# A change to a kernel

A Trainium2 kernel in raw Bass. Each change is traced through the code before it is run; then its result is given, and at the end why.

## The inputs

From the reference program:

~~~python
kernel_name = 'mk_flamingo_gated_d1_seqx_r4_7e499d'
~~~

The reference program's inputs, by name, type and shape:

~~~text
x: float32 [16, 128, 512]
ctx_2048: float32 [16, 128, 512]
g_xattn: float32 [1]
g_ffn: float32 [1]
L0_xattn_gamma: float32 []
L0_ffn_down_w: float32 [512, 256]
L0_ffn_down_b: float32 [256]
L0_ffn_up_w: float32 [256, 512]
L0_ffn_up_b: float32 [512]
L0_ffn_router_w: float32 [512, 8]
L0_ffn_router_b: float32 [8]
L0_ffn_shared_w1: float32 [256, 256]
L0_ffn_shared_b1: float32 [256]
L0_ffn_shared_w2: float32 [256, 256]
L0_ffn_shared_b2: float32 [256]
L0_ffn_core_w: float32 [512, 512]
L0_ffn_core_b: float32 [512]
L0_ffn_e0_w1: float32 [256, 256]
L0_ffn_e0_b1: float32 [256]
L0_ffn_e0_w2: float32 [256, 256]
L0_ffn_e0_b2: float32 [256]
L0_ffn_e1_w1: float32 [256, 512]
L0_ffn_e1_b1: float32 [512]
L0_ffn_e1_w2: float32 [512, 256]
L0_ffn_e1_b2: float32 [256]
L0_ffn_e2_w1: float32 [256, 768]
L0_ffn_e2_b1: float32 [768]
L0_ffn_e2_w2: float32 [768, 256]
L0_ffn_e2_b2: float32 [256]
L0_ffn_e3_w1: float32 [256, 1024]
L0_ffn_e3_b1: float32 [1024]
L0_ffn_e3_w2: float32 [1024, 256]
L0_ffn_e3_b2: float32 [256]
L0_ffn_e4_w1: float32 [256, 256]
L0_ffn_e4_b1: float32 [256]
L0_ffn_e4_w2: float32 [256, 256]
L0_ffn_e4_b2: float32 [256]
L0_ffn_e5_w1: float32 [256, 512]
L0_ffn_e5_b1: float32 [512]
L0_ffn_e5_w2: float32 [512, 256]
L0_ffn_e5_b2: float32 [256]
L0_ffn_e6_w1: float32 [256, 768]
L0_ffn_e6_b1: float32 [768]
L0_ffn_e6_w2: float32 [768, 256]
L0_ffn_e6_b2: float32 [256]
L0_ffn_e7_w1: float32 [256, 1024]
L0_ffn_e7_b1: float32 [1024]
L0_ffn_e7_w2: float32 [1024, 256]
L0_ffn_e7_b2: float32 [256]
~~~

## The kernel

This version passes the check below. Parts that the changes do not touch are left out, as marked.

~~~python
from contextlib import ExitStack
import numpy as np
import concourse.bass as bass
from concourse import mybir
F32 = mybir.dt.float32
F16 = mybir.dt.float16
U32 = mybir.dt.uint32
ALU = mybir.AluOpType
ACT = mybir.ActivationFunctionType
AX = mybir.AxisListType
P = 128
B, D, L = 16, 128, 512
NH, DH = 8, 16
QUADS = NH // 2
LB = L // P
SCALE = DH ** -0.5
EPS = 1e-5
HID = [256, 512, 768, 1024, 256, 512, 768, 1024]
E = len(HID)
LAT = 256
NT = sum(HID) // P
COST_LAMBDA = 1e-7
TILES = [h // P for h in HID] + [LAT // P]
FIRST = [sum(TILES[:e]) for e in range(E + 1)]
NTS = sum(TILES)
C_W1 = 0
C_W2 = C_W1 + NTS * LAT
C_DOWN = C_W2 + NTS * LAT
C_CORE = C_DOWN + LB * LAT
C_UP = C_CORE + LB * L
NCOL = C_UP + 2 * L
WCH = NCOL // B
R_ZERO = 127
R_MAX = 127
K_ID, K_M1, K_M2, K_ME, K_MO, K_PH, K_IOTA, K_COST, K_E = 0, 128, 256, 384, 385, 386, 388, 396, 428
NCONST = 460
class Tally:
    def __init__(self, sem, step=1):
        self.sem, self.step, self.value, self.at = sem, step, 0, {}
    def plan(self, *key, n=1):
        self.value += self.step * n
        self.at[key] = self.value
class Clock:
    def __init__(self, eng, period, setup, apart=False):
        self.eng, self.turn, self.period, self.setup = eng, None, period, setup
        self.apart = apart
    def wait(self, tally, *key, apart=False):
        if key not in tally.at:
            assert self.turn is None and key[0] < 0
            return
        v = tally.at[key]
        if self.turn is not None:
            later = (key[0] + self.period,) + key[1:]
            v = v + self.turn * (tally.at[later] - v)
            if apart or self.apart:
                v = self.eng.to_reg(v)
                self.eng.wait_ge(self.setup.sem, self.setup.value)
        self.eng.wait_ge(tally.sem, v)
    def index(self, n):
        return n if self.turn is None else n + self.turn * self.period
def pack(inputs):
    f = lambda a: np.asarray(a)
    kt = lambda w: f(w).reshape(-1, P, f(w).shape[1]).transpose(1, 0, 2)
    g = lambda n: inputs["L0_ffn_" + n]
    experts = [f"e{e}_" for e in range(E)] + ["shared_"]
    w1 = [kt(g(n + "w1")).reshape(P, 2, -1, P).transpose(0, 2, 1, 3).reshape(P, -1) for n in experts]
    w2 = [kt(g(n + "w2")).reshape(P, -1) for n in experts]
    rest = [kt(g(n)).reshape(P, -1) for n in ("down_w", "core_w", "up_w")]
    wall = np.ascontiguousarray(np.concatenate(w1 + w2 + rest, 1))
    col = lambda n: f(g(n)).reshape(-1, P).T
    bcol = np.ascontiguousarray(np.concatenate(
        [col(n + "b1") for n in experts] + [col("down_b")], 1))
    b2 = np.zeros((P, LAT), np.float32)
    for e in range(E):
        b2[e] = f(g(f"e{e}_b2"))
    b2[E] = f(g("shared_b2"))
    rw = np.zeros((P, LB, 32), np.float32)
    rw[:, :, :E] = kt(g("router_w"))
    return wall, bcol, b2, rw
def constants():
    c = np.zeros((P, NCONST), np.float32)
    c[:, K_ID:K_ID + P] = np.eye(P)
    for q in range(4):
        c[32 * q:32 * q + E, K_M1:K_M1 + E] = 1 - np.eye(E)
    c[0:E, K_M2:K_M2 + E] = 1
    c[E, K_M2 + E] = 0.1
    even = (np.arange(P) % 32) < DH
    c[:, K_ME], c[:, K_MO] = even, ~even
    c[:, K_PH] = -0.5
    c[:, K_IOTA:K_IOTA + E] = np.arange(E)
    c[:, K_COST:K_COST + 4 * E] = np.tile(np.float32(COST_LAMBDA) * np.array([2 * LAT * h for h in HID], np.float32), 4)
    c[:, K_E:K_E + 4 * E] = np.e
    return c
def program(nc, x, ctx_kv, gx, gf, gamma, wall, bcol, b2, rw, rb, upb, coreb, const, ones, out):
    att = nc.dram_tensor("att_scratch", [B, P, L], F32, kind="Internal").ap()
    sq = nc.dram_tensor("q_scratch", [B, 2, P, L], F16, kind="Internal").ap()
    sk = nc.dram_tensor("k_scratch", [B, 2, P, L], F16, kind="Internal").ap()
    sd = nc.dram_tensor("den_scratch", [B, 2, NH, L], F32, kind="Internal").ap()
    with ExitStack() as whole:
        ps = lambda n, s, c: c.enter_context(nc.psum_tensor(n, s, F32))
        sb = lambda n, s, d=F32, c=whole: c.enter_context(nc.sbuf_tensor(n, s, d))
        sem = lambda n: whole.enter_context(nc.semaphore(n))
        keep = {
            "cst": sb("cst", [P, NCONST]), "whi": sb("whi", [P, NCOL], F16), "wlo": sb("wlo", [P, NCOL], F16),
            "gate": sb("gate", [P, 6]),
            "X": sb("X", [P, G4, L]), "XA": sb("XA", [P, G4, L]), "u": sb("u", [P, G4, L]),
        }
        with ExitStack() as c:
            parts_a, ends = attention(nc, c, keep, sb, ps, sem, x, ctx_kv, gx, gf, gamma, wall, const, ones, att, sq, sk, sd)
        with ExitStack() as c:
            parts_b = ffn(nc, c, keep, sb, ps, sem, ends, x, att, bcol, b2, rw, rb, upb, coreb, out)
            block = c.enter_context(nc.Block())
            def both(name):
                def run(eng):
                    tail, rest = parts_b[name](eng)
                    parts_a[name](eng, tail)
                    rest()
                return run
            block.sync(both("sync"))
            block.tensor(both("tensor"))
            block.scalar(both("scalar"))
            block.vector(both("vector"))
            block.gpsimd(both("gpsimd"))
def attention(nc, c, keep, sb, ps, sem, x, ctx_kv, gx, gf, gamma, wall, const, ones, att, sq, sk, sd):
    cst, whi, wlo, gate = keep["cst"], keep["whi"], keep["wlo"], keep["gate"]
    ident = cst[:, K_ID:K_ID + P]
    A = lambda n, s, d=F32: sb(n, s, d, c)
    X, XA, u = keep["X"], keep["XA"], keep["u"]
    xt = [X[:, i, :] for i in range(2)]
    ct = [X[:, 2 + i, :] for i in range(2)]
    wst = [v[:, :, :].rearrange("p t q -> p (t q)")[:, 0:WCH] for v in (XA, u)]
    stacks = lambda i: [A(f"{n}{i}", [P, 2, QUADS, L], F16) for n in ("QS", "KS")] + [A(f"VT{i}", [P, LB, 2, QUADS, 32])]
    pair = [stacks(0)]
    qhl = [A(f"qhl{i}", [P, 2, L], F16) for i in range(2)]
    khl = [A(f"khl{i}", [P, 2, L], F16) for i in range(2)]
    qf, stats = A("qf", [P, L]), A("stats", [P, 6])
    pair.append(stacks(1))
    QS, KS, VT = zip(*pair)
    mx = A("mx", [P, 32])
    mrow = A("mrow", [16, P], F16)
    Pb = [A(f"P{i}", [P, L]) for i in range(8)]
    mv = [A(f"mv{i}", [P, 2]) for i in range(2)]
    ln = [A(f"ln{i}", [P, 4]) for i in range(2)]
    U = [A(f"U{g}", [P, L]) for g in range(2)]
    tn = A("tn", [P, L])
    cme = A("cme", [P, 2])
    dc, rc = A("dc", [P, NH * L // P]), A("rc", [P, NH * L // P])
    rd = A("rd", [P, L])
    ao = [A(f"ao{i}", [P, L]) for i in range(2)]
    nat = [ps(f"nat{i}", [P, 2, L], c) for i in range(2)]
    ring = [ps(f"ring{i}", [P, L], c) for i in range(3)]
    pv = ps("pv", [P, L], c)
    T = lambda n, step=1: Tally(sem(n), step)
    t_cst, t_gates, t_one, t_vt, t_gate = T("a_cst", 16), T("a_gates", 16), T("a_ones", 16), T("a_vt"), T("a_gate")
    t_set = [T(f"a_set{i}") for i in range(2)]
    t_x, t_c, t_wl = ([T(f"{n}_in{i}", 16) for i in range(2)] for n in ("x", "ctx", "w"))
    t_sq, t_sk = T("q_out", 16), T("k_out", 16)
    t_stk = [T(f"stack_in{g}", 16) for g in range(2)]
    t_m = [T(f"max_row_in{g}", 16) for g in range(2)]
    t_ds, t_dc, t_rs, t_rb = T("den_out", 16), T("den_in", 16), T("recip_out", 16), T("recip_in", 16)
    t_st = T("att_out", 16)
    t_nat, t_ring, t_pv = T("pe_nat"), T("pe_ring"), T("pe_pv")
    t_use, t_ev = T("act_ring"), T("act_evac")
    t_wh = T("act_whi")
    t_max, t_dve, t_pool = T("dve_max"), T("dve_small"), T("pool")
    t_cst.plan("all")
    STEPS, BEHIND = 8, 8
    def pe_jobs(w):
        jobs = []
        for s in range(STEPS):
            t, n = divmod(STEPS * w + s - BEHIND, STEPS)
            for half in range(2):
                if w < B:
                    jobs.append(("nat", w, 2 * s + half))
                if 0 <= t < B:
                    jobs += [("st", t, n, 2 * half), ("st", t, n, 2 * half + 1)]
            t, n = divmod(STEPS * w + s - BEHIND - 1, STEPS)
            if 0 <= t < B:
                jobs.append(("pv", t, n))
            if s == 0 and 1 <= w <= B:
                jobs.append(("m", w - 1, 1))
            if s == 1 and w < B:
                jobs += [("vt", w, 0), ("vt", w, 1)]
            if s == 5 and w < B:
                jobs.append(("m", w, 0))
        return jobs
    WINDOWS = range(B + 2)
    ring_keys = []
    for w in WINDOWS:
        for kind, *key in pe_jobs(w):
            if kind == "nat":
                t_nat.plan(*key); t_max.plan(*key)
            elif kind == "pv":
                t_pv.plan(*key)
                if key[1] % 4 == 3:
                    t_ev.plan(key[0], key[1] // 4)
            else:
                k = (key[0], kind, *key[1:])
                ring_keys.append(k)
                t_ring.plan(*k); t_use.plan(*k)
    place = {k: n for n, k in enumerate(ring_keys)}
    def dve_small(w):
        return ([(w + 1, "stats"), (w + 1, "aggr")] if w + 1 < B else []) + \
               ([(w - 2, "recip")] if w >= 2 else [])
    def pool_jobs(w):
        jobs = []
        if w + 1 < B:
            keys, queries = ("kh", "kl"), ("negm", "veps", "rstd", "rs", "qf", "qh", "ql")
            jobs += [(w + 1, n) for n in (queries + keys if w < 0 else keys + queries)]
        if w >= 2:
            jobs += [(w - 2, n) for n in ("na", "nb", "num")]
        if 0 <= w < B:
            jobs += [(w, "wlo")]
        if w >= 2:
            jobs += [(w - 2, "att")]
        return jobs
    for w in range(-1, B + 2):
        for k in dve_small(w):
            t_dve.plan(*k)
        for k in pool_jobs(w):
            t_pool.plan(*k)
        if w + 1 < B:
            for t_ in (t_x[(w + 1) % 2], t_c[(w + 1) % 2], t_sq, t_sk):
                t_.plan(w + 1)
            for g in range(2):
                t_stk[g].plan(w + 1, n=6)
        if 0 <= w < B:
            t_wl[w % 2].plan(w)
            t_wh.plan(w)
            for g in range(2):
                t_m[g].plan(w)
        if w >= 2:
            t_ds.plan(w - 2, n=2)
            t_rb.plan(w - 2)
            for t_ in (t_dc, t_rs, t_st):
                t_.plan(w - 2)
    def over_windows(eng, body, tail, apart=False):
        ck = Clock(eng, 2, t_cst, apart)
        for w in range(-1, 4):
            body(ck, w)
        with eng.Fori(0, (B - 6) // 2) as turn:
            ck.turn = turn
            body(ck, 4)
            body(ck, 5)
        ck.turn = None
        for w in range(B - 2, B + 2):
            tail.get(w, lambda: None)()
            body(ck, w)
    def sync(sp, tail):
        def stack(ck, b, g, side):
            scr, dst, parts, stored = ((sq, QS[b % 2], (0, 1, 0), t_sq), (sk, KS[b % 2], (0, 0, 1), t_sk))[side]
            ck.wait(stored, b)
            ck.wait(t_ring, b - 2, "st", 4 * g + 3, 3)
            if b < 2:
                sp.wait_ge(t_set[b].sem, 2)
            for n, part in enumerate(parts):
                src = scr[ck.index(b), part].rearrange("(j g d) q -> g d j q", g=2, d=DH)[g]
                sp.dma_start(dst[DH * n:DH * n + DH, g, :, :], src).then_inc(t_stk[g].sem, 16)
        def row_of_ones(i):
            sp.wait_ge(t_set[i].sem, 2)
            sp.dma_start(KS[i][R_MAX:R_MAX + 1, :, :, :].rearrange("o g j q -> o (g j q)"), ones).then_inc(t_one.sem, 16)
        def load_x(ck, b):
            ck.wait(t_pool, b - 2, "qf")
            sp.dma_start(xt[b % 2], x[ck.index(b)]).then_inc(t_x[b % 2].sem, 16)
        def load_ctx(ck, b):
            ck.wait(t_pool, b - 2, "kl")
            ck.wait(t_ring, b - 2, "vt", 1)
            sp.dma_start(ct[b % 2], ctx_kv[ck.index(b)]).then_inc(t_c[b % 2].sem, 16)
        def load_weights(ck, n):
            ck.wait(t_pool, n - 2, "wlo")
            sp.dma_start(wst[n % 2], wall[:, bass.ds(ck.index(n) * WCH, WCH)]).then_inc(t_wl[n % 2].sem, 16)
        def body(ck, w):
            b, t = w + 1, w - 2
            if w < 0:
                load_x(ck, 0)
                sp.dma_start(cst[:, :], const).then_inc(t_cst.sem, 16)
                load_ctx(ck, 0)
                for dst, src in ((gate[:, 0:1], gx.partition_broadcast(P)),
                                 (gate[:, 1:2], gf.partition_broadcast(P)), (gate[:, 2:3], gamma.partition_broadcast(P))):
                    sp.dma_start(dst, src).then_inc(t_gates.sem, 16)
                load_x(ck, 1)
                load_ctx(ck, 1)
                load_weights(ck, 0)
            if 0 <= w < B - 2:
                load_x(ck, w + 2)
            if 0 <= w < B - 1:
                load_weights(ck, w + 1)
            if t >= 0:
                ck.wait(t_ev, t, 1)
                for g in range(2):
                    r = DH * (1 - g)
                    sp.dma_start(sd[ck.index(t), 0].rearrange("(j g) q -> g j q", g=2)[g], U[g][r:P:32, :]).then_inc(t_ds.sem, 16)
            if 0 <= w < B - 2:
                load_ctx(ck, w + 2)
            if t >= 0:
                ck.wait(t_ds, t)
                ck.wait(t_dve, t - 1, "recip")
                sp.dma_start(dc[:, :], sd[ck.index(t), 0].rearrange("h (s q) -> (h s) q", s=P // NH)).then_inc(t_dc.sem, 16)
            if b < B:
                for side in ((0, 1) if w < 0 else (1, 0)):
                    scr, parts, t_, last = ((sq, qhl, t_sq, "ql"), (sk, khl, t_sk, "kl"))[side]
                    ck.wait(t_pool, b, last)
                    sp.dma_start(scr[ck.index(b)].rearrange("t p q -> p t q"), parts[b % 2][:, :, :]).then_inc(t_.sem, 16)
                stack(ck, b, 0, 0 if w < 0 else 1)
                stack(ck, b, 0, 1 if w < 0 else 0)
            if t >= 0:
                ck.wait(t_dve, t, "recip")
                sp.dma_start(sd[ck.index(t), 1].rearrange("h (s q) -> (h s) q", s=P // NH), rc[:, :]).then_inc(t_rs.sem, 16)
                ck.wait(t_rs, t)
                ck.wait(t_pool, t - 1, "att")
                sp.dma_start(rd[:, :], sd[ck.index(t), 1].unsqueeze(1).broadcast_to([NH, DH, L])).then_inc(t_rb.sem, 16)
                ck.wait(t_pool, t, "att")
                sp.dma_start(att[ck.index(t)], ao[t % 2][:, :]).then_inc(t_st.sem, 16)
            if b < B:
                stack(ck, b, 1, 1)
                stack(ck, b, 1, 0)
            if w < 0:
                row_of_ones(0)
                row_of_ones(1)
        over_windows(sp, body, tail, apart=True)
    def tensor(pe, tail):
        pe.wait_ge(t_cst.sem, 16)
        def ring_free(ck, key):
            n = place[key] - 3
            if n >= 0:
                ck.wait(t_use, *ring_keys[n])
        def body(ck, w):
            if w < 0:
                return
            for kind, b, *rest in pe_jobs(w):
                i = b % 2
                if kind == "nat":
                    k, = rest
                    g, j = k // 8, k % 8 // 2
                    if k % 8 == 0:
                        ck.wait(t_stk[g], b)
                    ck.wait(t_max, *((b, k - 2) if k >= 2 else (b - 1, k + 14)))
                    for h in range(2):
                        q0 = (2 * (k % 2) + h) * P
                        m = pe.matmul(nat[k % 2][:, h, :], QS[i][0:R_ZERO, g, j, q0:q0 + P], KS[i][0:R_ZERO, g, j, :],
                                      start=True, stop=True)
                    m.then_inc(t_nat.sem, 1)
                elif kind == "st":
                    s, j = rest
                    g, lb = s // 4, s % 4
                    if lb == 0 and j == 0:
                        ck.wait(t_m[g], b)
                        if b == 0 and g == 0:
                            pe.wait_ge(t_one.sem, 16 * 2)
                    key = (b, "st", s, j)
                    ring_free(ck, key)
                    pe.matmul(ring[place[key] % 3][:, :], KS[i][0:R_MAX + 1, g, j, lb * P:lb * P + P],
                              QS[i][0:R_MAX + 1, g, j, :], start=True, stop=True).then_inc(t_ring.sem, 1)
                elif kind == "pv":
                    s, = rest
                    g, lb = s // 4, s % 4
                    if s == 0:
                        ck.wait(t_use, b, "vt", 1)
                    if lb == 0:
                        ck.wait(t_ev, *((b, 0) if g else (b - 1, 1)))
                    ck.wait(t_use, b, "st", s, 3)
                    for j in range(QUADS):
                        m = pe.matmul(pv[32 * j:32 * j + 32, :], VT[i][:, lb, g, j, :], Pb[4 * (s % 2) + j][:, :],
                                      start=(lb == 0), stop=(lb == 3))
                    m.then_inc(t_pv.sem, 1)
                elif kind == "m":
                    g, = rest
                    key = (b, "m", g)
                    ck.wait(t_max, b, 8 * g + 7)
                    ring_free(ck, key)
                    pe.transpose(ring[place[key] % 3][0:16, 0:P], mx[:, 16 * g:16 * g + 16], ident).then_inc(t_ring.sem, 1)
                else:
                    a, = rest
                    key = (b, "vt", a)
                    if a == 0:
                        ck.wait(t_c[b % 2], b)
                    ring_free(ck, key)
                    for n in range(2):
                        lb = 2 * a + n
                        m = pe.transpose(ring[place[key] % 3][:, n * P:n * P + P], ct[i][:, lb * P:lb * P + P], ident)
                    m.then_inc(t_ring.sem, 1)
        over_windows(pe, body, tail)
    def scalar(act, tail):
        act.wait_ge(t_gates.sem, 16 * 3)
        act.activation(gate[:, 3:5], gate[:, 0:2], ACT.Tanh).then_inc(t_gate.sem, 1)
        act.wait_ge(t_vt.sem, 2)
        def max_row(ck, b, g):
            ck.wait(t_use, b, "m", g)
            act.dma_start(QS[b % 2][R_MAX:R_MAX + 1, g, :, :].rearrange("o j q -> o (j q)").rearrange("o (r p) -> o r p", p=P),
                          mrow[:, :]).then_inc(t_m[g].sem, 16)
        def body(ck, w):
            if w < 0:
                return
            row = None
            for kind, b, *rest in pe_jobs(w):
                i = b % 2
                if kind == "nat":
                    n, piece = rest[0] // 2 - 3, WCH // 4
                    if rest[0] % 2 == 0 and 0 <= n < 4:
                        if n == 0:
                            ck.wait(t_wl[w % 2], w)
                        m = act.copy(whi[:, bass.ds(ck.index(w) * WCH + n * piece, piece)], wst[w % 2][:, n * piece:(n + 1) * piece])
                        if n == 3:
                            m.then_inc(t_wh.sem, 1)
                    continue
                if kind == "pv":
                    s, = rest
                    if s % 4 == 3:
                        g = s // 4
                        ck.wait(t_pv, b, s)
                        ck.wait(t_pool, b - 1, "nb")
                        ck.wait(t_ds, b - 1)
                        act.copy(U[g][:, :], pv[:, :]).then_inc(t_ev.sem, 1)
                    continue
                key = (b, kind, *rest)
                bank = ring[place[key] % 3]
                ck.wait(t_ring, *key)
                if kind == "st":
                    s, j = rest
                    if j == 0:
                        ck.wait(t_pv, *((b, s - 2) if s >= 2 else (b - 1, s + 6)))
                    act.activation(Pb[4 * (s % 2) + j][:, :], bank[:, :], ACT.Exp).then_inc(t_use.sem, 1)
                    if row:
                        max_row(ck, *row)
                        row = None
                elif kind == "m":
                    g, = rest
                    if g == 1:
                        ck.wait(t_m[0], b)
                    else:
                        ck.wait(t_m[1], b - 1)
                    act.mul(mrow[:, :], bank[0:16, 0:P], -1.0).then_inc(t_use.sem, 1)
                    row = b, g
                else:
                    a, = rest
                    src = bank[:, 0:2 * P].rearrange("p (l j g d) -> p l g j d", l=2, g=2, d=DH)
                    for g in range(2):
                        m = act.copy(VT[i][:, 2 * a:2 * a + 2, g, :, DH * g:DH * g + DH], src[:, :, g, :, :])
                    m.then_inc(t_use.sem, 1)
            if row:
                max_row(ck, *row)
        over_windows(act, body, tail)
    def vector(dve, tail):
        dve.memset(KS[0][:, :, :, :], 0.0).then_inc(t_set[0].sem, 1)
        def small(ck, b, what):
            i = b % 2
            if what == "stats":
                ck.wait(t_x[b % 2], b)
                dve.bn_stats(stats[:, :], xt[i]).then_inc(t_dve.sem, 1)
            elif what == "aggr":
                ck.wait(t_dve, b, "stats", apart=True)
                dve.bn_aggr(mv[i][:, :], stats[:, :]).then_inc(t_dve.sem, 1)
            else:
                ck.wait(t_dc, b)
                ck.wait(t_rs, b - 1)
                dve.reciprocal(rc[:, :], dc[:, :]).then_inc(t_dve.sem, 1)
        def body(ck, w):
            todo = dve_small(w)
            if w < 0:
                small(ck, *todo.pop(0))
                small(ck, *todo.pop(0))
                dve.memset(QS[0][:, :, :, :], 0.0).then_inc(t_set[0].sem, 1)
            if 0 <= w < B:
                for k in range(16):
                    ck.wait(t_nat, w, k)
                    dve.tensor_reduce(mx[:, 2 * k:2 * k + 2], nat[k % 2][:, :, :], AX.X, ALU.max).then_inc(t_max.sem, 1)
                    if todo and (k in (1, 2) and todo[0][1] != "recip" or k == 9):
                        small(ck, *todo.pop(0))
            for job in todo:
                small(ck, *job)
            if w < 0:
                dve.memset(KS[1][:, :, :, :], 0.0).then_inc(t_set[1].sem, 1)
                dve.memset(QS[1][:, :, :, :], 0.0).then_inc(t_set[1].sem, 1)
        over_windows(dve, body, tail)
    def gpsimd(pool, tail):
        for i in range(2):
            pool.memset(VT[i][:, :, :, :, :], 1.0).then_inc(t_vt.sem, 1)
        pool.wait_ge(t_cst.sem, 16)
        def job(ck, b, what):
            i = b % 2
            done = lambda ins: ins.then_inc(t_pool.sem, 1)
            v, m = ln[i], mv[i]
            if what == "na":
                ck.wait(t_ev, b, 1)
                ck.wait(t_pool, b - 1, "att")
                done(pool.tensor_scalar(tn[:, :], U[0][:, :], cme[:, 0:1], 1.0, ALU.mult, ALU.mult))
            elif what == "nb":
                ck.wait(t_st, b - 2)
                done(pool.tensor_scalar(ao[i][:, :], U[1][:, :], cme[:, 1:2], 1.0, ALU.mult, ALU.mult))
            elif what == "num":
                ck.wait(t_pool, b, "nb")
                done(pool.tensor_tensor(tn[:, :], tn[:, :], ao[i][:, :], ALU.add))
            elif what == "att":
                ck.wait(t_rb, b)
                ck.wait(t_pool, b, "num")
                done(pool.tensor_tensor(ao[i][:, :], tn[:, :], rd[:, :], ALU.mult))
            elif what == "negm":
                ck.wait(t_dve, b, "aggr")
                done(pool.tensor_scalar(v[:, 0:1], m[:, 0:1], -1.0, None, ALU.mult))
            elif what == "veps":
                done(pool.tensor_scalar(v[:, 1:2], m[:, 1:2], EPS, None, ALU.add))
            elif what == "rstd":
                ck.wait(t_pool, b, "veps")
                done(pool.tensor_tensor(v[:, 2:3], v[:, 1:2], cst[:, K_PH:K_PH + 1], ALU.pow))
            elif what == "rs":
                ck.wait(t_pool, b, "rstd")
                done(pool.tensor_scalar(v[:, 3:4], v[:, 2:3], SCALE, None, ALU.mult))
            elif what == "qf":
                ck.wait(t_pool, b, "rs")
                done(pool.tensor_scalar(qf[:, :], xt[i], v[:, 0:1], v[:, 3:4], ALU.add, ALU.mult))
            elif what == "qh":
                ck.wait(t_pool, b, "qf")
                ck.wait(t_sq, b - 2)
                done(pool.tensor_scalar(qhl[i][:, 0, :], qf[:, :], 1.0, 1.0, ALU.mult, ALU.mult))
            elif what == "ql":
                ck.wait(t_pool, b, "qh")
                done(pool.tensor_tensor(qhl[i][:, 1, :], qf[:, :], qhl[i][:, 0, :], ALU.subtract))
            elif what == "kh":
                ck.wait(t_c[b % 2], b)
                ck.wait(t_sk, b - 2)
                done(pool.tensor_scalar(khl[i][:, 0, :], ct[i], 1.0, 1.0, ALU.mult, ALU.mult))
            elif what == "kl":
                ck.wait(t_pool, b, "kh")
                done(pool.tensor_tensor(khl[i][:, 1, :], ct[i], khl[i][:, 0, :], ALU.subtract))
            elif what == "wlo":
                ck.wait(t_wh, b)
                cols = bass.ds(ck.index(b) * WCH, WCH)
                done(pool.tensor_tensor(wlo[:, cols], wst[i], whi[:, cols], ALU.subtract))
        def body(ck, w):
            for k in pool_jobs(w):
                tail.get(k, lambda: None)()
                job(ck, *k)
            if w < 0:
                pool.wait_ge(t_gate.sem, 1)
                pool.tensor_tensor(gate[:, 5:6], gate[:, 3:4], gate[:, 2:3], ALU.mult).then_inc(t_gate.sem, 1)
                pool.wait_ge(t_gate.sem, 2)
                pool.tensor_scalar(cme[:, 0:2], cst[:, K_ME:K_ME + 2], gate[:, 5:6], None, ALU.mult).then_inc(t_gate.sem, 1)
                pool.wait_ge(t_gate.sem, 3)
        over_windows(pool, body, tail, apart=True)
    def free_stacks(eng):
        eng.wait_ge(t_ring.sem, t_ring.at[B - 2, "st", 7, 3])
    def free_early(eng):
        eng.wait_ge(t_ring.sem, t_ring.at[B - 2, "st", 7, 3])
        eng.wait_ge(t_pv.sem, t_pv.at[B - 2, 7])
        eng.wait_ge(t_sq.sem, t_sq.value)
        eng.wait_ge(t_sk.sem, t_sk.value)
    def free_products(eng):
        eng.wait_ge(t_pv.sem, t_pv.value)
        eng.wait_ge(t_use.sem, t_use.value)
        eng.wait_ge(t_ev.sem, t_ev.value)
    def free_hosts(eng):
        eng.wait_ge(t_pool.sem, t_pool.at[B - 1, "wlo"])
        eng.wait_ge(t_ring.sem, t_ring.at[B - 1, "vt", 1])
    def free_all(eng):
        eng.wait_ge(t_st.sem, t_st.value)
    def stored(eng, b):
        eng.wait_ge(t_st.sem, t_st.at[b,])
    def scores_read(eng):
        eng.wait_ge(t_max.sem, t_max.value)
    return ({"sync": sync, "tensor": tensor, "scalar": scalar, "vector": vector, "gpsimd": gpsimd},
            {"stacks": free_stacks, "early": free_early, "products": free_products, "hosts": free_hosts, "all": free_all,
             "stored": stored, "scores": scores_read})
ORDER = [3, 7, E, 2, 6, 1, 5, 0, 4]
SEQ = [(e, n) for e in ORDER for n in range(TILES[e])]
G4 = 4
NG = B // G4
def ffn(nc, c, keep, sb, ps, sem, ends, x, att, bcol, b2, rw, rb, upb, coreb, out):
    cst, whi, wlo, gate = keep["cst"], keep["whi"], keep["wlo"], keep["gate"]
    ident = cst[:, K_ID:K_ID + P]
    A = lambda n, s, d=F32: sb(n, s, d, c)
    X, XA, u = keep["X"], keep["XA"], keep["u"]
    uh, ul = A("uh", [P, LB, L], F16), A("ul", [P, LB, L], F16)
    bc, b2s, rws = A("bc", [P, NTS + 2]), A("b2s", [P, LAT]), A("rws", [P, LB, 32])
    rbb, tb, lp = A("rbb", [P, G4, E]), A("tb", [P, L]), A("lp", [P, L])
    gb, zs, Z = A("gb", [P, NT]), A("zs", [P, LAT]), A("Z", [P, LAT])
    st, mv, lnv = A("st4", [P, G4, 6]), A("mv4", [P, G4, 2]), A("ln4", [P, 2, G4])
    uf = A("uf", [P, LB, L])
    gbs = XA[:, :, :].rearrange("p t q -> p (t q)").bitcast(F16)
    gbh, gbl = (gbs[:, k * NT * 32:(k + 1) * NT * 32].rearrange("p (n c) -> p n c", c=32) for k in range(2))
    gf_, gh, gl = A("gf", [P, 2, L]), A("gh", [P, 2, L], F16), A("gl", [P, 2, L], F16)
    lg, pe_, pp, t8, t8i = A("lg", [P, G4, E]), A("pexp", [P, G4, E]), A("pp", [P, G4, E]), A("top", [P, G4, 8]), A("topi", [P, G4, 8], U32)
    red = A("red", [P, 8, G4])
    tif, m1, m2 = A("tif", [P, G4, 2]), A("m1", [P, G4, E]), A("m2", [P, G4, E])
    Gp, GT = A("Gp", [P, G4, P]), A("GT", [P, L])
    af = [A(f"af{i}", [P, L]) for i in range(3)]
    ah = [A(f"ah{i}", [P, L], F16) for i in range(3)]
    al = [A(f"al{i}", [P, L], F16) for i in range(3)]
    acc = A("acc", [P, G4, LAT])
    guh, gul = A("guh", [P, LB, L], F16), A("gul", [P, LB, L], F16)
    XB = A("XB", [P, G4, L])
    oh, ol = A("oh", [P, 2, L], F16), A("ol", [P, 2, L], F16)
    Y = [ps(f"Y{i}", [P, G4, LAT], c) for i in range(2)]
    H = [ps(f"H{i}", [P, L], c) for i in range(4)]
    T = lambda n, step=1: Tally(sem(n), step)
    t_in, t_xx, t_o = T("f_in", 16), T("f_x", 16), T("f_out", 16)
    t_in.plan("all", n=6)
    t_pe, t_act, t_dve, t_pool = T("f_pe"), T("f_act"), T("f_dve"), T("f_pool")
    NA = len(SEQ)
    LAG = 2
    PE_FRONT = {29: ("lg", 0), 30: ("lt", 0), 31: ("h", 0), 33: ("h", 1)}
    pe_ops = []
    for n in range(NA + LAG):
        if n < NA:
            pe_ops.append(("a", n))
        if n == 3:
            pe_ops.append(("gt", 0))
        if n >= LAG:
            pe_ops.append(("y", n - LAG))
        if 24 <= n < 24 + LB:
            pe_ops.append(("uT", n - 24))
        if n in PE_FRONT:
            pe_ops.append(PE_FRONT[n])
    pe_ops += [("core", 0), ("ot", 0), ("ot", 1), ("core", 1), ("fin", 0), ("fin", 1), ("core", 2), ("fin", 2), ("core", 3), ("fin", 3)]
    ring = [("fin", k[1]) if k[0] == "core" else k for k in pe_ops if k[0] not in ("y", "fin")]
    bank = {k: n % 4 for n, k in enumerate(ring)}
    bank["fin", G4 - 1] = 1
    ACT_EMPTIES = ("uT", "lg", "h", "a", "gt")
    def y_last(e):
        return SEQ.index((e, TILES[e] - 1))
    act_ops = []
    for n in range(NA):
        act_ops.append(("a", n))
        if n in (4, 6, 8, 10):
            act_ops.append(("gu", (n - 4) // 2))
        if n == 3:
            act_ops.append(("gt", 0))
        if 24 <= n < 24 + LB:
            act_ops.append(("uT", n - 24))
        if n in PE_FRONT and PE_FRONT[n][0] != "lt":
            act_ops.append(PE_FRONT[n])
    act_ops += [("ot", 0), ("ot", 1)]
    router = ["lred", "lb", "lmx", "lsub", "psum", "prcp", "pp"] + [f"max{t}" for t in range(G4)] + \
             [f"idx{t}" for t in range(G4)] + ["tif", "dz", "e1", "g1", "g2", "m1", "m2", "G1", "G2"]
    steps = {31: router[:4], 36: router[4:11], 37: router[11:17], 38: router[17:]}
    dve_ops = [("r", "G")]
    for n in range(NA):
        dve_ops.append(("al", n))
        if n in (5, 7, 9, 11):
            dve_ops.append(("gul", (n - 5) // 2))
        if n >= 3 and SEQ[n - 3][1] == TILES[SEQ[n - 3][0]] - 1:
            dve_ops += [("acc", SEQ[n - 3][0], t) for t in range(G4)]
        if 14 <= n < 14 + G4:
# ... lines 643 to 672 left out
    FRONT = ("x1", "stats", "aggr", "negm", "rstd", "u", "uT", "uh", "ul", "lg", "lt", "h", "gh", "gl", "r", "pexp", "e2")
    def ahead(op):
        return int(op[0] in FRONT and op != ("r", "G"))
    def of_group(ops, r):
        if r < 0:
            late = {("pexp", 0): 1, ("gh", 0): 2, ("pexp", 1): 3, ("gh", 1): 4, ("pexp", 2): 5, ("pexp", 3): 5, ("e2", 0): 6}
            ops = sorted(ops, key=lambda op: 6 if op[0] == "r" and op[1] not in router[:4] else late.get(op, 0))
        for op in ops:
            if 0 <= r + ahead(op) < NG:
                yield (r + ahead(op), *op)
# ... lines 683 to 691 left out
    def first_front(eng, ops, do, *names):
        for k in of_group(ops, -1):
            if k[1] in (names or LATE):
                do(Clock(eng, 1, t_in), *k)
    LATE = set(FRONT) - {"x1", "stats", "aggr", "negm", "rstd", "u", "uT", "e2"}
    def over_groups(eng, ops, do, apart=False):
        ck = Clock(eng, 1, t_in, apart)
        ended = False
        for k in of_group(ops, 0):
            if k[1] in ("guh", "gul", "xb", "ot") and not ended:
                ends["all"](eng)
                ended = True
            do(ck, *k)
        with eng.Fori(0, NG - 2) as turn:
            ck.turn = turn
            for k in of_group(ops, 1):
                do(ck, *k)
        ck.turn = None
        for k in of_group(ops, NG - 1):
            do(ck, *k)
    def sync(sp):
        def loads(ck, r):
            for t in range(G4):
                ck.wait(t_pool, r - 1, "xb", t)
            ck.wait(t_dve, r - 1, "stats", G4 - 1)
            ck.wait(t_pool, r - 1, "u", G4 - 1)
            rows = bass.ds(ck.index(r) * G4, G4)
            sp.dma_start(X[:, :, :], x[rows].rearrange("t p q -> p t q")).then_inc(t_xx.sem, 16)
            sp.dma_start(XA[:, :, :], att[rows].rearrange("t p q -> p t q")).then_inc(t_xx.sem, 16)
        def body(ck, r):
            if r + 1 < NG:
                loads(ck, r + 1)
            for t in range(G4):
                ck.wait(t_dve, r, "fin", t)
                sp.dma_start(out[ck.index(r) * G4 + t], XB[:, t, :]).then_inc(t_o.sem, 16)
        ck = Clock(sp, 1, t_in, apart=True)
        def before_16():
            ends["hosts"](sp)
            ends["stored"](sp, G4 - 1)
            loads(ck, 0)
            ends["stacks"](sp)
            for dst, src in ((bc[:, :], bcol), (b2s[:, :], b2), (rws[:, :, :], rw), (tb[:, :], upb.partition_broadcast(P)),
                             (lp[:, :], coreb.partition_broadcast(P)),
                             (rbb[:, :, :], rb.unsqueeze(0).broadcast_to([G4, E]).partition_broadcast(P))):
                sp.dma_start(dst, src).then_inc(t_in.sem, 16)
        def rest():
            sp.wait_ge(t_z.sem, 4)
            ends["all"](sp)
            body(ck, 0)
            with sp.Fori(0, NG - 2) as turn:
                ck.turn = turn
                body(ck, 1)
            ck.turn = None
            body(ck, NG - 1)
            sp.wait_ge(t_o.sem, t_o.value)
        return {B: before_16}, rest
    def tensor(pe):
        def three(dst, wc, mh, ml, first, last, swap=False, skip=False):
            for n, (a, b) in enumerate(((whi, mh), (wlo, mh), (whi, ml))):
                l, r = (b, a[:, wc]) if swap else (a[:, wc], b)
                m = pe.matmul(dst, l, r, start=first and n == 0, stop=last and n == 2, skip_group_check=skip)
            return m
        def bias_products(lo, hi):
            for n in range(lo, hi, 4):
                for k, (g_, w_, q) in enumerate((g_, w_, q) for g_, w_ in ((gbh, whi), (gbl, whi), (gbh, wlo)) for q in range(4)):
                    wc = slice(C_W2 + (n + q) * LAT, C_W2 + (n + q + 1) * LAT)
                    m = pe.matmul(Y[0][32 * q:32 * q + 32, 0, :], g_[:, n + q, :], w_[:, wc],
                                  start=(n == 0 and k < 4), stop=(n == NT - 4 and k >= 8))
            return m
        def last_user(ck, r, key):
            same = [k for k in ring if bank[k] == bank[key]]
            p, turn = same.index(key), r - ahead(key)
            before = [(turn + ahead(k), k) for k in reversed(same[:p])] + [(turn - 1 + ahead(k), k) for k in reversed(same)]
            for group, k in before:
                if 0 <= group < NG:
                    reader = t_act if k[0] in ACT_EMPTIES else t_dve
                    return ck.wait(reader, group, *(("r", "lred") if k[0] == "lt" else k))
        def do(ck, r, name, i):
            key = (name, i) if name != "core" else ("fin", i)
            if key in bank and not (name == "fin"):
                last_user(ck, r, key)
            if name != "y":
# ... lines 774 to 808 left out
            elif name == "y":
                e, n = SEQ[i]
                o = ORDER.index(e)
                if i == 0 and r == 0:
                    pe.wait_ge(t_z.sem, 7)
                if n == 0:
# ... lines 815 to 820 left out
                for t in range(G4):
                    first = n == 0 and t % 2 == 0
                    dst = Y[o % 2][:, t, :]
                    if e == E and n == 0:
                        if t == 0:
                            ck.wait(t_act, r, "gt", 0)
# ... lines 827 to 896 left out
        def before_17():
            ends["early"](act)
            act.wait_ge(t_in.sem, t_in.value)
            act.activation(gb[:, :], bc[:, 0:NT], ACT.Gelu).then_inc(t_z.sem, 1)
        def rest():
            first_front(act, act_ops, do, "uT")
            act.wait_ge(t_zp.sem, 1)
            ends["products"](act)
            first_front(act, act_ops, do)
            act.wait_ge(t_z.sem, 4)
            act.copy(zs[:, :], Y[0][:, 0, :]).then_inc(t_z.sem, 1)
            act.wait_ge(t_z.sem, 6)
            act.copy(Z[:, :], Y[1][:, 0, :]).then_inc(t_z.sem, 1)
            over_groups(act, act_ops, do)
        return {B + 1: before_17}, rest
    def vector(dve):
        wide = lambda v: v.unsqueeze(2).broadcast_to([P, G4, E])
        R = lambda n: red[:, n, :]
        iota = cst[:, K_IOTA:K_IOTA + E].unsqueeze(1).broadcast_to([P, G4, E])
        def route(ck, r, what):
# ... lines 917 to 952 left out
            if what == "e1":
                ck.wait(t_pool, r, "e2", 0)
                return dve.tensor_scalar(R(5), R(4), 1.0, None, ALU.add)
            if what == "g1":
                own("e1")
# ... lines 958 to 974 left out
            return dve.tensor_tensor(Gp[:, :, 0:E], m1[:, :, :], m2[:, :, :], ALU.add)
        def do(ck, r, name, i, t=None):
            if name == "ul":
                ck.wait(t_act, r, "uT", i)
# ... lines 979 to 994 left out
            elif name == "acc":
# ... lines 996 to 1001 left out
                if o == 0:
                    ck.wait(t_pe, r - 1, "ot", 1)
                    ck.wait(t_dve, r, "r", "G")
                    m = dve.tensor_scalar(a, y, Gp[:, t, e:e + 1], None, ALU.mult)
                else:
                    ck.wait(t_dve, r, "acc", ORDER[o - 1], t)
# ... lines 1008 to 1028 left out
        def before_16():
            ends["stacks"](dve)
            first_front(dve, dve_ops, do, "stats", "aggr")
            dve.memset(gbh[:, :, :], 0.0).then_inc(t_zd.sem, 1)
            dve.memset(gbl[:, :, :], 0.0).then_inc(t_zd.sem, 1)
            dve.wait_ge(t_in.sem, t_in.value)
            dve.tensor_tensor(rbb[:, :, :], rbb[:, :, :], cst[:, K_COST:K_COST + G4 * E].rearrange("p (t e) -> p t e", t=G4),
                              ALU.subtract).then_inc(t_zd.sem, 1)
        def before_17():
            dve.wait_ge(t_zd.sem, 3)
            dve.wait_ge(t_z.sem, 1)
            for e in range(E):
                n = slice(FIRST[e], FIRST[e] + TILES[e])
                m = dve.tensor_copy(gbh[:, n, e], gb[:, n])
            m.then_inc(t_z.sem, 1)
            dve.wait_ge(t_z.sem, 2)
            for e in range(E):
                n = slice(FIRST[e], FIRST[e] + TILES[e])
                m = dve.tensor_tensor(gbl[:, n, e], gb[:, n], gbh[:, n, e], ALU.subtract)
            m.then_inc(t_z.sem, 1)
        def rest():
            ends["products"](dve)
            dve.memset(Gp[:, :, :], 0.0).then_inc(t_zd.sem, 1)
            dve.wait_ge(t_zd.sem, 4)
            dve.memset(Gp[:, :, E:E + 1], 1.0).then_inc(t_zd.sem, 1)
            dve.wait_ge(t_zd.sem, 5)
            first_front(dve, dve_ops, do)
            over_groups(dve, dve_ops, do)
        return {B: before_16, B + 1: before_17}, rest
    def gpsimd(pool):
        cast = lambda dst, src, by=1.0: pool.tensor_scalar(dst, src, by, 1.0, ALU.mult, ALU.mult)
        base = cst[:, K_E:K_E + G4 * E]
        def do(ck, r, name, i):
# ... lines 1062 to 1089 left out
            elif name == "negm":
                ck.wait(t_dve, r, "aggr", G4 - 1)
                m = pool.tensor_scalar(lnv[:, 0, :], mv[:, :, 0], -1.0, 1.0, ALU.mult, ALU.mult)
            elif name == "rstd" and i == 0:
                m = pool.tensor_scalar(lnv[:, 1, :], mv[:, :, 1], EPS, None, ALU.add)
            elif name == "rstd":
                ck.wait(t_pool, r, "rstd", 0)
# ... lines 1097 to 1102 left out
        def before_att_14():
            first_front(pool, pool_ops, do, "x1", "negm", "rstd", "u")
            pool.wait_ge(t_in.sem, t_in.value)
            pool.tensor_tensor(tb[:, :], tb[:, :], lp[:, :], ALU.add).then_inc(t_zp.sem, 1)
            pool.wait_ge(t_zp.sem, 1)
            pool.tensor_scalar(tb[:, :], tb[:, :], gate[:, 4:5], 1.0, ALU.mult, ALU.mult).then_inc(t_zp.sem, 1)
        def rest():
            first_front(pool, pool_ops, do, "e2")
            over_groups(pool, pool_ops, do, apart=True)
        def before_att_15():
            pool.wait_ge(t_zp.sem, 2)
            ends["products"](pool)
            first_front(pool, pool_ops, do)
        return {(B - 2, "att"): before_att_14, (B - 1, "att"): before_att_15}, rest
    return {"sync": sync, "tensor": tensor, "scalar": scalar, "vector": vector, "gpsimd": gpsimd}
def kernel(**inputs):
# ... lines 1119 to 1129 left out
    args = {n: nc.dram_tensor(f"in_{n}", a.shape, mybir.dt.from_np(a.dtype), kind="ExternalInput").ap()
            for n, a in data.items()}
    out = nc.dram_tensor("out_0", (B, D, L), F32, kind="ExternalOutput").ap()
# ... lines 1133 to 1136 left out
~~~

## The check

Each version is built for the chip and then run in the instruction-level simulator with its race detector on. The run must end, and the outputs must be finite and agree with the reference within bounds. A version can fail by a data race, a semaphore race, a deadlock, NaN or inf, wrong values, a read of memory that it has not written, or a refusal by the build. The simulator fills memory that was never written with NaN and refuses most reads of bytes that still belong to an earlier tile.

## Change 1, to the kernel above

~~~diff
--- before.py
+++ after.py
@@ -164,7 +164,7 @@
     t_wh = T("act_whi")
     t_max, t_dve, t_pool = T("dve_max"), T("dve_small"), T("pool")
     t_cst.plan("all")
-    STEPS, BEHIND = 8, 8
+    STEPS, BEHIND = 8, 6
     def pe_jobs(w):
         jobs = []
         for s in range(STEPS):
@@ -181,7 +181,7 @@
                 jobs.append(("m", w - 1, 1))
             if s == 1 and w < B:
                 jobs += [("vt", w, 0), ("vt", w, 1)]
-            if s == 5 and w < B:
+            if s == 4 and w < B:
                 jobs.append(("m", w, 0))
         return jobs
     WINDOWS = range(B + 2)
~~~

### Trace

1. Hunk one sets `STEPS, BEHIND = 8, 6`, moving the "st" and "pv" jobs in `pe_jobs`. This touches `ring` banks, `pv`, `Pb`, and the plans of `t_ring`, `t_use`, `t_pv`, `t_ev`. Hunk two moves `("m", w, 0)` from step 5 to step 4, touching `mx`, `mrow`, row 127 of `QS` and `t_m[0]`.

2. Schedule by hand. "st" uses `divmod(8*w + s - 6, 8)`. In window 0, steps 0 to 5 give t = -1 and no job. Step 6 gives (0, 0) and step 7 gives (0, 1). In window 1, steps 0 to 5 give (0, 2) to (0, 7), and steps 6 and 7 give (1, 0) and (1, 1). Window 16 ends with (15, 7) at step 5. "pv" uses `8*w + s - 7`: window 0 step 7 gives (0, 0), and window 16 step 6 gives (15, 7). Every tile is still covered within `range(B + 2)`. With the old 8, window 0 held no "st" at all.

3. Do the plans stay linear for the `Fori`? Window 0 now has 2 vt + 1 m + 8 st = 11 ring jobs. Each middle window has 32 + 2 + 2 = 36, a multiple of 3, so `place[key] % 3` repeats with period 2 windows. The bank choice in the loop body holds, and the keys two windows later exist. This closes.

4. Does group 0's maximum exist when "m" runs at step 4? `ck.wait(t_max, b, 8 * g + 7)` needs nat 0 to 7, which steps 0 to 3 issue earlier. In step 4 the order is nat 8, st pair, nat 9, st pair, pv, m. The vector loop reduces k = 0 to 7 without depending on "m". This closes on tensor order.

5. Is the row of maxima delivered before the first "st" that needs it? On the tensor queue, the job (0, "st", 0, 0) at window 0 step 6 has lb = 0 and j = 0, so it runs `ck.wait(t_m[g], b)` with g = 0 and b = 0. `t_m[0]` is planned as 16 for b = 0. Its only increment is the DMA in `max_row`.

6. Who issues that DMA? Scalar's `body` sets `row = b, g` in the "m" branch and calls `max_row` at two places: after an "st" activation (`if row:`), and after the whole job loop. The walk of `pe_jobs(0)` on scalar is as follows. vt 0 and 1 at step 1 precede "m". At step 4, m(0, 0) runs `act.mul(mrow...)` and sets row = (0, 0). Step 5 has nat 10 and 11, which leave by `continue` before any flush. Its "pv" is t = -1 and absent. Step 6 has nat 12, again `continue`. Then comes (0, "st", 0, 0).

7. For that job scalar first runs `ck.wait(t_ring, *key)`. The increment comes from the tensor matmul of the same key, which stands behind `ck.wait(t_m[0], 0)`. `max_row(0, 0)` comes only after that activation in scalar's program. So tensor waits for the row DMA, the DMA waits for scalar's activation, and scalar waits for tensor's matmul. The Trainium skill's architecture page says that each engine has its own instruction stream and that they synchronize only through semaphores. No other stream increments `t_m[0]`, so the circle is closed on every schedule.

8. Could the old order have met the same circle? m(0, 0) stood at step 5 of window 0 with no "st" after it, so the flush at the end of `body` issued the DMA. Tensor waited only in window 1. The circle is therefore new.

9. Middle windows: in window w ≥ 1, m(w, 0) at step 4 is followed by st (w-1, 7, 0) at step 5. That job needs only the already issued row (w-1, 1), so the flush happens there, before (w, "st", 0, 0) at step 6. m(w-1, 1) at step 0 is flushed by st (w-1, 3) at step 1, before st (w-1, 4) at step 2. Only window 0 is cyclic.

10. Does something fail before the stall? Up to nat 12 of window 0, the "nat" reads wait on `t_stk` and `t_max`, and ring reuse waits on `t_use`. The first "st" never starts, so its new reads do not occur. `t_one` needs 32, which sync's window -1 supplies independently. No new operand shape or space appears. Lines left out in `tensor`, `scalar` and the FFN lie after this point.

11. Forecast: the certain fault is the circle among `t_m[0]`, `t_ring` and scalar's deferred `max_row` in window 0. The run is expected to stop without ending.

Verdict before the run: it deadlocks (chance of passing: 2 in 100).

### Result

The version deadlocked.

~~~text
DeadlockException: Deadlock detected!
simulate(): machine quiescent with 23 timeline(s) still parked — deadlock:
  core 0 I-125: parked on SemWait { wait: SyncWait { sync_type: semaphore, id: 125, ant_name: Some("pe_ring"), wait_mode: sem_ge_imm, wait_value: Some(22), wait_reg: None }, receive_overhead_ns: 0 }
  core 0 I-6109: parked on SemWait { wait: SyncWait { sync_type: semaphore, id: 125, ant_name: Some("pe_ring"), wait_mode: sem_ge_imm, wait_value: Some(4), wait_reg: None }, receive_overhead_ns: 8 }
  core 0 I-794: parked on SemWait { wait: SyncWait { sync_type: semaphore, id: 117, ant_name: Some("max_row_in0"), wait_mode: sem_ge_imm, wait_value: Some(16), wait_reg: None }, receive_overhead_ns: 12 }
  core 0 I-8160: parked on SemWait { wait: SyncWait { sync_type: semaphore, id: 124, ant_name: Some("pe_nat"), wait_mode: sem_ge_imm, wait_value: Some(14), wait_reg: None }, receive_overhead_ns: 7 }
[cut]
~~~

## Trying a fix

Steps 5 to 7 found it: `max_row_in0` parked at 16 is tensor's `t_m[0]` wait, and `pe_ring` parked at 4 is scalar's wait for key (0, "st", 0, 0). The pending row DMA must be issued before scalar waits for another ring key.

~~~diff
--- before.py
+++ after.py
@@ -415,4 +415,7 @@
                 key = (b, kind, *rest)
                 bank = ring[place[key] % 3]
+                if row:
+                    max_row(ck, *row)
+                    row = None
                 ck.wait(t_ring, *key)
                 if kind == "st":
@@ -421,7 +424,4 @@
                         ck.wait(t_pv, *((b, s - 2) if s >= 2 else (b - 1, s + 6)))
                     act.activation(Pb[4 * (s % 2) + j][:, :], bank[:, :], ACT.Exp).then_inc(t_use.sem, 1)
-                    if row:
-                        max_row(ck, *row)
-                        row = None
                 elif kind == "m":
                     g, = rest
~~~

`max_row` now waits only for the `act.mul` already issued, so the row of (0, 0) is sent before scalar waits for `pe_ring` 4. One DMA per row remains, so counts are unchanged. The stack refills now wait for "st" jobs at steps 1 and 5, still after tensor's `t_stk` waits at steps 0 and 4. The evacuations at steps 2 and 6 keep their waits acyclic. The left-out handover to `ffn` is the main risk. Chance of passing: 86 in 100.

The patched version passed the check.

The run confirms that sending the row before scalar's next `t_ring` wait opens the circle, and that the schedule with `BEHIND` at 6 and "m" at step 4 also passes; it was not run on a chip. The patch cures the fault and keeps the whole change. It moves the call ahead of scalar's next `t_ring` wait in every window that has an "m" job, though by step 9's argument only window 0 needed the earlier call.

## Why change 1 failed

A post that another engine waits for has to stand, in its own engine's program, before any wait that this other engine satisfies only afterwards. The rule comes from the code's program order and the message. Before the change, the `max_row` call after the job loop in `body` served window 0, which held no "st". A chip would hang too: the Trainium skill's page on debugging hangs names an unsatisfiable set of semaphore waits as a cause.

The trace in hindsight. The trace's forecast was right, and steps 6 and 7 decided it. Step 10's "Up to nat 12" is borne out by the wait for `pe_nat` at 14, since nat 13 is the 14th plan. Step 8 is right that at 8 the first "st" falls in window 1. The failing run never let tensor and scalar leave window 0, so it left step 9 untested. The patched version ran through the later windows, but with the row sent earlier there too, so the old place of the flush in those windows is still untested. The finding rested on no left-out lines.

To carry over. When a change moves jobs in a software pipeline, check that any DMA or other post held back until after a later job is still issued before its own engine waits for a job that needs that post; walk the first window separately from the steady ones.
